# Two-layer modulated convolution network with gated and per-head feed-forward blocks

A Trainium2 kernel in raw Bass, and a series of changes to it. Each change is traced through the code, then its result is given.

The kernel runs two layers, one `nc.Block()` each, over `TURNS` = 8 turns of 16 samples. In a turn the tensor engine writes convolutions and feed-forward products into eight PSUM banks, the scalar and vector engines split operands into high and low parts for float32r matmuls, and the sync queue moves the residual `res` and most other data. Between these, six `step`/`keep` pairs build the next turn's composed filters, and layer 1's opening turn also runs the stages of an edge network (`net_products`/`net_values`) in the same two banks as that layer's steps, `cbanks`. Layer 1's first filters are built by a "bridge" in layer 0's last turn. Counted semaphores such as `S.kept`, `S.lifted`, `S.seed`, `S.z_ready` and `B.out_done` order all cross-engine uses.

## The inputs

The reference program's inputs, by name, type and shape:

~~~text
x: float32 [128, 32, 512]
cond_512: float32 [128, 64]
L0_cond_weights: float32 [4, 32, 32, 3]
L0_cond_biases: float32 [4, 32]
L0_cond_mod_w: float32 [4, 32, 64]
L0_cond_mod_b: float32 [4, 32]
L0_ffn_w_gate_up: float32 [2752, 512]
L0_ffn_w_down: float32 [512, 1376]
L1_cond_weights: float32 [4, 32, 32, 3]
L1_cond_biases: float32 [4, 32]
L1_cond_mod_w: float32 [4, 32, 64]
L1_cond_mod_b: float32 [4, 32]
L1_ffn_up: float32 [16, 32, 128]
L1_ffn_down: float32 [16, 128, 32]
L1_ffn_perm: int32 [512]
~~~

## The kernel

This version passes the check below. Parts that the changes do not touch are left out, as marked.

~~~python
from contextlib import ExitStack
import numpy as np
import concourse.bass as bass
from concourse import mybir
F32 = mybir.dt.float32
F32R = mybir.dt.float32r
I32 = mybir.dt.int32
ALU = mybir.AluOpType
ACT = mybir.ActivationFunctionType
BATCH, CH, LEN = 128, 32, 512
P = 128
J = 4
NBLK = LEN // J
STYLE = 64
KT = 3
LAYERS = 4
SCALE = float(1.0 / np.sqrt(CH * KT ** 2))
EPS = 1e-8
BLUR = [0.125, 0.375, 0.375, 0.125]
TB = 16
TOK = TB * CH
TURNS = BATCH // TB
GB = 4
GROUPS = BATCH // GB
SUBS = TB // GB
HB = TB // 2
HN = HB * CH
INNER = NBLK - 2
TQ, TL, TU = 5, 7, 9
WINDOWS = 3 * J
FF = 1376
FCH = [(c, min(P, FF - c)) for c in range(0, FF, P)]
NF = len(FCH)
HEADS, HM = 16, 128
HPQ = P // CH
SEG = 3
NX, N1, NY, NZ, NV, NVB = 12, 10, 17, 14, 12, 9
A0, A1, A2, A3, D3, D1, S2, S3 = range(8)
NTAB = 8
# ... lines 40 to 49 left out
class Sems:
    def __init__(self, ctx, nc, L):
        def sem(name):
            return ctx.enter_context(nc.semaphore(f"{name}_{L}"))
# ... lines 54 to 100 left out
E_DMAS = J * J
STEPS = 6
STEP_SQ, STEP_SUMS, STEP_TAB, STEP_A4 = 11, 12, 25, 26
STEP_LIFT = 36
STEP_STYLED = 47
# ... lines 106 to 126 left out
def build(nc, d, out):
    x1_dram = nc.dram_tensor("x1_scratch", [BATCH, CH, J, NBLK], F32, kind="Internal").ap()
    x_of = [d["x0"], x1_dram]
    y_of = [x1_dram, out]
    a4_dram = [nc.dram_tensor(f"a4_rows_{L}", [BATCH, CH], F32, kind="Internal").ap() for L in range(2)]
    edge_dram = [nc.dram_tensor(f"edge_rows_{L}", [2 * SEG, J, GROUPS, GB, CH], F32, kind="Internal").ap()
                 for L in range(2)]
    MM = nc.tensor.matmul
    V = nc.vector
    with ExitStack() as top:
        def sb(name, shape, dt=F32, c=top):
            return c.enter_context(nc.sbuf_tensor(name, shape, dt))
        bank = [top.enter_context(nc.psum_tensor(f"bank{i}", [P, 512], F32)) for i in range(8)]
        sems = [Sems(top, nc, L) for L in range(2)]
        zeroed = top.enter_context(nc.semaphore("zeroed"))
        pick_in = top.enter_context(nc.semaphore("pick_in"))
        zeros_ready = top.enter_context(nc.semaphore("zeros_ready"))
        pick_ready = top.enter_context(nc.semaphore("pick_ready"))
# ... lines 145 to 190 left out
        class Link:
            def __init__(self, eng, vec):
                self.eng, self.vec, self.done = eng, vec, 0
            def __call__(self, ins):
                self.done += 1
                ins.then_inc(self.vec, 1)
                self.eng.wait_ge(self.vec, self.done)
            def at(self, step):
                assert self.done == step, (self.done, step)
        def load_styles(sp, L):
            S = sems[L]
# ... lines 202 to 204 left out
        def load_lifts(sp, L):
            S = sems[L]
# ... lines 207 to 210 left out
        N_STYLE, N_LIFT = 4, 8
        def load_a4(q, L, t):
            q.dma_start(a4[:], a4_dram[L].rearrange("b o -> (b o)")[bass.ds(t * TOK, TOK)]
                        .partition_broadcast(KT * CH)).then_inc(sems[L].a4_in, 16)
# ... lines 215 to 239 left out
        def style_factors_1(dve, L, link, b):
            S = sems[L]
# ... lines 242 to 254 left out
        def style_factors_2(dve, L, link, b):
            S = sems[L]
# ... lines 257 to 270 left out
        def style_factors_3(dve, L, link, b):
            S = sems[L]
# ... lines 273 to 294 left out
        def step(pe, L, t, n, banks):
            S = sems[L]
            a, b = banks
            hh, st = divmod(n, 3)
            if n > 0:
                pe.wait_ge(S.kept, STEPS * t + n)
            if st == 0:
                pe.wait_ge(S.seed, 4 * t + 2 * (hh + 1))
                MM(a[:, 0:HN], lift1[:, 0:P], r0, start=True, stop=True)
                last = MM(a[0:CH, HN:2 * HN], lift1[:, P:P + CH], r0, start=True, stop=True)
            if st == 1:
                la, lb = (x.rearrange("p a b -> p (a b)") for x in (lift2a[:], lift2b))
                for c0, at in ((0, 0), (3 * CH, HN)):
                    MM(a[:, at:at + HN], la[:, c0:c0 + P], h1a[:], start=True, stop=False)
                    last = MM(a[:, at:at + HN], lb[:, c0:c0 + P], h1b, start=False, stop=True)
            if st == 2:
                MM(a[:, 0:HN], lift3b[:, 0:P], h2b[:], start=True, stop=True)
                MM(a[:, HN:2 * HN], lift3a[:, 0:P], h2a[:], start=True, stop=False)
                MM(a[:, HN:2 * HN], lift3b[:, P:2 * P], h2b[:], start=False, stop=True)
                last = MM(b[0:CH, 0:HN], lift3a[:, P:P + CH], h2a[:], start=True, stop=True)
            last.then_inc(S.lifted, 1)
        def first_matrix(dve, L, t, hh):
            S = sems[L]
            f = tab[0:KT * CH, A3, bass.ds(t * TB + hh * HB, HB)].unsqueeze(2).to_broadcast([KT * CH, HB, CH])
            w = w4[:].unsqueeze(1).to_broadcast([KT * CH, HB, CH])
            V.tensor_tensor(r0.rearrange("p (b o) -> p b o", b=HB), w, f, ALU.mult).then_inc(S.seed, 1)
            dve.wait_ge(S.a4_in, 16 * t + 16)
            dve.wait_ge(S.seed, 4 * t + 2 * hh + 1)
            V.tensor_tensor(r0, r0, a4[:, hh * HN:(hh + 1) * HN], ALU.mult).then_inc(S.seed, 1)
        def keep(dve, L, t, n, banks):
            S = sems[L]
            a, b = banks
            hh, st = divmod(n, 3)
            dve.wait_ge(S.lifted, STEPS * t + n + 1)
            if st == 2 and not (isinstance(t, int) and t == 0 and hh == 0):
                dve.wait_ge(S.e_in[1 - hh], 16 * E_DMAS * t + 16 * E_DMAS * hh)
            tiles = {0: ((h1a[:], a, 0, P), (h1b, a, HN, CH)),
                     1: ((h2a[:], a, 0, P), (h2b[:], a, HN, P)),
                     2: ((h3[:, 0, :], a, 0, P), (h3[:, 1, :], a, HN, P), (h3[0:CH, 2, :], b, 0, CH))}[st]
            for dst, src, at, m in tiles:
                f = tab[0:m, (A2, A1, A0)[st], bass.ds(t * TB + hh * HB, HB)].unsqueeze(2).to_broadcast([m, HB, CH])
                last = V.tensor_tensor(dst.rearrange("p (b o) -> p b o", b=HB),
                                       src[0:m, at:at + HN].rearrange("p (b o) -> p b o", b=HB), f, ALU.mult)
            last.then_inc(S.kept, 1)
            if n == 0:
                first_matrix(dve, L, t, 1)
        def net_tiles(steps, one, two, ta, bd, e, banks, net_in):
            G = steps.groups
            wide = G * SEG
            def view(t, n):
                return t[:, 0:wide * n].rearrange("p (g s n) -> p g s n", g=G, s=SEG)
            return {"nx": view(one, NX), "n1": view(two, N1), "ny": view(one, NY), "nz": view(two, NZ),
                    "nv": view(one, NV), "nvb": view(two, NVB), "ta": ta, "view": view,
                    "no": ta[:, 0:SEG * G * J].rearrange("p (s j g) -> p s g j", s=SEG, j=J),
                    "bd": bd.rearrange("p (l n) -> p l n", n=P),
                    "e": e.rearrange("p (r s n) -> p r s n", r=2, s=SEG),
                    "steps": steps, "banks": banks, "net_in": net_in}
        def net_products(pe, L, T, stage):
            S = sems[L]
            bd, at = T["bd"], T["steps"]
            G = at.groups
# ... lines 356 to 364 left out
            if stage == 1:
                pe.wait_ge(S.net_in, T["net_in"])
                pe.wait_ge(S.vec, at.x)
                for c, (g0, gn) in enumerate(at.one_chunks):
                    taps(cols(banks[c], gn, N1), 0, range(KT), [win("nx", g0, gn, k, N1) for k in range(KT)])
            if stage == 2:
                pe.wait_ge(S.vec, at.one)
                for c, (g0, gn) in enumerate(at.one_chunks):
                    taps(cols(banks[2 * c], gn, 9), 1, (0, 2), [win("n1", g0, gn, 1, 9), win("n1", g0, gn, 0, 9)])
# ... lines 374 to 388 left out
        def net_values(dve, L, T, link, stage):
            S = sems[L]
            at = T["steps"]
            G = at.groups
# ... lines 393 to 410 left out
            if stage == 0:
                link.at(at.before)
                if L == 0:
                    dve.wait_ge(S.net_in, 32)
                else:
                    dve.wait_ge(sems[0].ends_kept, at.g0 + G)
# ... lines 417 to 457 left out
            if stage == 5:
# ... lines 459 to 462 left out
                link.at(at.edge)
        def net_left(pe, L, T, stage):
            at = T["steps"]
            pe.wait_ge(sems[L].vec, (at.x, at.one, at.y, at.v, at.o, at.edge)[stage])
        def store_edges(sp, L, T, stored):
            at = T["steps"]
            sp.wait_ge(sems[L].vec, at.edge)
            G = at.groups
# ... lines 471 to 485 left out
        def load_res(sp, L, t, s, res):
            NR = res.shape[1]
            x_rows = x_of[L].rearrange("b c j n -> (b c) (j n)")
            sp.dma_start(res[:, s % NR, :], x_rows[bass.ds(t * TOK + s * P, P), :]).then_inc(sems[L].res_in[s % NR], 16)
        def store_out(sp, L, t, s, res):
            NR = res.shape[1]
            y_rows = y_of[L].rearrange("b c j n -> (b c) (j n)")
            sp.wait_ge(sems[L].out_ready, SUBS * t + s + 1 + OUT0)
            sp.dma_start(y_rows[bass.ds(t * TOK + s * P, P), :], res[:, s % NR, :]).then_inc(sems[L].out_done[s % NR], 16)
        def reload_res(sp, L, t, s, res):
            NR = res.shape[1]
            if L == 0:
                sp.wait_ge(sems[L].ends_kept, SUBS * t + s + 1)
            sp.wait_ge(sems[L].out_done[s % NR], 16 * (SUBS // NR * t + s // NR + 1))
            load_res(sp, L, *((t, s + NR) if s + NR < SUBS else (t + 1, s + NR - SUBS)), res)
        def sync_turn(sp, L, t, res, edges=None):
            S = sems[L]
            NR = res.shape[1]
# ... lines 504 to 514 left out
        def convolve(pe, L, t, zero_rows=None):
            S = sems[L]
# ... lines 517 to 533 left out
            if zero_rows is not None:
                pe.wait_ge(S.rows_in, 16 * J * t + 16 * J)
                for g in range(SUBS):
                    MM(bank[g][:, :], pick[:], rows[:, g, :], start=False, stop=True).then_inc(S.conv_ready, 1)
        def three(dst, w_hi, w_lo, m_hi, m_lo, first, final):
            MM(dst, w_hi, m_hi, start=first, stop=False)
# ... lines 540 to 545 left out
        def z_high_parts(act, L, t, z_hi):
            for g in range(SUBS):
                act.wait_ge(sems[L].conv_ready, SUBS * t + g + 1)
                nc.scalar.activation(z_view(z_hi, g), z_bank(g), ACT.Copy).then_inc(sems[L].z_high, 1)
        def z_low_parts(dve, L, t, z_hi, z_lo):
            for g in range(SUBS):
                dve.wait_ge(sems[L].z_high, SUBS * t + g + 1)
                V.tensor_tensor(z_view(z_lo, g), z_bank(g), z_view(z_hi, g).bitcast(F32),
                                ALU.subtract).then_inc(sems[L].z_ready, 1)
        def add_residual(dve, L, t, res, banks, end=None):
            S = sems[L]
            NR = res.shape[1]
# ... lines 558 to 565 left out
        with ExitStack() as ctx:
            S, N = sems
# ... lines 568 to 588 left out
            with ExitStack() as pre:
# ... lines 590 to 593 left out
                T = net_tiles(NetSteps(0, GROUPS, STEP_STYLED, 0), before_rows[:], two, ta, bd, e,
# ... lines 595 to 606 left out
            N_GU = len(pieces)
# ... lines 608 to 611 left out
            BRIDGE = {1: {1: ("style", 0)}, 2: {1: ("style", 1)}, 3: {1: ("style", 2)}, 4: {1: ("net", 1)},
# ... lines 613 to 615 left out
            NT = (GROUPS // 2) * SEG
# ... lines 617 to 624 left out
            with nc.Block() as block:
                @block.sync
                def _(sp):
                    load_styles(sp, 0)
                    sp.dma_start(pick_raw, d["pick"]).then_inc(pick_in, 16)
                    load_lifts(sp, 0)
                    sp.dma_start(xe1[:], d["xe0"]).then_inc(S.net_in, 16)
                    sp.dma_start(T["bd"], d["bd"][0]).then_inc(S.net_in, 16)
                    sp.wait_ge(S.vec, STEP_A4)
                    sp.dma_start(a4_dram[0], a4t[:]).then_inc(S.a4_out, 16)
                    sp.wait_ge(S.a4_out, 16)
                    sp.wait_ge(pick_ready, 1)
                    load_a4(sp, 0, 0)
                    sp.wait_ge(S.vec, STEP_STYLED)
                    load_x(sp, 0, 0)
                    sp.wait_ge(zeroed, 2)
                    for hh in range(2):
                        sp.wait_ge(S.kept, 3 * (hh + 1))
                        spread(sp, 0, hh)
                    store_edges(sp, 0, T, 1)
                    load_rows(sp, 0, 0)
                    sp.wait_ge(S.piece_lo, len(pieces))
                    for s in range(2):
                        load_res(sp, 0, 0, s, res)
                    with sp.Fori(0, TURNS - 1) as t:
                        sync_turn(sp, 0, t, res)
                    t = TURNS - 1
                    sp.wait_ge(S.conv_ready, SUBS * TURNS)
                    load_styles(sp, 1)
                    load_lifts(sp, 1)
                    sp.dma_start(T1["bd"], d["bd"][1]).then_inc(N.net_in, 16)
                    sp.wait_ge(N.vec, STEP_A4)
                    sp.dma_start(a4_dram[1], a4t[:]).then_inc(N.a4_out, 16)
                    sp.wait_ge(N.a4_out, 16)
                    load_a4(sp, 1, 0)
                    load_x(sp, 1, 0)
                    store_edges(sp, 1, T1, 1)
                    load_rows(sp, 1, 0)
                    sp.wait_ge(N.kept, 3)
                    spread(sp, 1, 0)
                    sp.wait_ge(S.second_ready, NF * TURNS)
                    x_rows = x_of[0].rearrange("b c j n -> (b c) (j n)")
                    sp.dma_start(res_end[:], x_rows[t * TOK + 2 * P:(t + 1) * TOK, :]
                                 .rearrange("(s p) n -> p s n", p=P)).then_inc(S.res_end_in, 16)
                    sp.wait_ge(N.kept, 6)
                    spread(sp, 1, 1)
                    for s in range(SUBS):
                        store_out(sp, 0, t, s, res if s < 2 else res_end)
                @block.gpsimd
                def _(pool):
                    for i, (src, hi, lo) in enumerate(pieces):
                        if i == 2:
                            nc.gpsimd.memset(taps_e[:, 0:J - 1, :], 0.0).then_inc(zeroed, 1)
                            nc.gpsimd.memset(taps_e[:, 2 * J + 1:3 * J, :], 0.0).then_inc(zeroed, 1)
                        raw = places[i % 4][0:hi.shape[0], 0:hi.shape[1]]
                        pool.wait_ge(S.piece_hi, i + 1)
                        nc.gpsimd.tensor_tensor(lo, raw, hi.bitcast(F32), ALU.subtract).then_inc(S.piece_lo, 1)
                    def keep_ends(t, s, tile):
                        pool.wait_ge(S.out_ready, SUBS * t + s + 1 + OUT0)
                        tile = tile[:, s % 2, :].rearrange("p (j n) -> p n j", j=J)
                        ends = xe1[:, bass.ds(t * SUBS + s, 1), :, :]
                        for e, n0 in ((0, 0), (1, NBLK - 2)):
                            last = nc.gpsimd.tensor_copy(ends[:, 0, e, :].rearrange("p (n j) -> p n j", j=J),
                                                         tile[:, n0:n0 + 2, :])
                        last.then_inc(S.ends_kept, 1)
                    with pool.Fori(0, TURNS - 1) as t:
                        for s in range(SUBS):
                            keep_ends(t, s, res)
                    for s in range(SUBS):
                        keep_ends(TURNS - 1, s, res if s < 2 else res_end)
                @block.tensor
                def _(pe):
# ... lines 697 to 731 left out
                    def bridge_left(c):
                        for kind, n in BRIDGE.get(c, {}).values():
# ... lines 734 to 737 left out
                            if kind == "step":
                                pe.wait_ge(N.kept, n + 1)
                    def turn(t, more):
                        pe.wait_ge(S.out_ready, SUBS * t + OUT0)
                        if more:
                            step(pe, 0, t + 1, 0, (bank[4], bank[5]))
                        pe.wait_ge(S.z_ready, SUBS * t + SUBS)
                        for c in range(NF):
                            if more and 2 <= c <= STEPS:
                                pe.wait_ge(S.kept, STEPS * t + STEPS + c)
                            if not more:
                                bridge_left(c - 1)
                                gate_up(t, c, lambda: bridge(t, c, 0))
                            else:
                                gate_up(t, c)
                            other = pair(c + 1)
                            if c >= 1:
                                pe.wait_ge(S.mul_done, NF * t + c)
                            if more and 1 <= c < STEPS:
                                step(pe, 0, t + 1, c, other)
                            if not more:
                                bridge(t, c, 1)
                            if c == 1 and more:
                                pe.wait_ge(S.kept, STEPS * t + STEPS + 1)
                            if c >= 1:
                                down(t, c - 1)
                        down(t, NF - 1)
                        pe.wait_ge(S.mul_done, NF * t + NF)
                        if more:
                            convolve(pe, 0, t + 1)
                        else:
                            convolve(pe, 1, 0)
# ... lines 770 to 775 left out
                    net_products(pe, 0, T, 1)
                    step(pe, 0, 0, 2, first)
                    step(pe, 0, 0, 3, first)
                    net_products(pe, 0, T, 2)
                    step(pe, 0, 0, 4, first)
                    step(pe, 0, 0, 5, first)
                    net_products(pe, 0, T, 3)
                    net_products(pe, 0, T, 4)
# ... lines 784 to 789 left out
                    pe.wait_ge(S.piece_lo, len(pieces))
                    with pe.Fori(0, TURNS - 1) as t:
                        turn(t, True)
                    turn(TURNS - 1, False)
                @block.scalar
                def _(act):
                    def load_piece(i):
                        src, hi, lo = pieces[i]
                        act.dma_start(places[i % 4][0:hi.shape[0], 0:hi.shape[1]], src).then_inc(S.piece_in[i % 4], 16)
                    for i in range(4):
                        load_piece(i)
                    act.wait_ge(pick_in, 16)
                    nc.scalar.activation(pick[:], pick_raw, ACT.Copy).then_inc(pick_ready, 1)
                    style_root(act, 0)
                    for i, (src, hi, lo) in enumerate(pieces):
                        act.wait_ge(S.piece_in[i % 4], 16 * (i // 4 + 1))
                        nc.scalar.activation(hi, places[i % 4][0:hi.shape[0], 0:hi.shape[1]],
                                             ACT.Copy).then_inc(S.piece_hi, 1)
                        if i >= 1 and i + 3 < len(pieces):
                            act.wait_ge(S.piece_lo, i)
                            load_piece(i + 3)
                    act.wait_ge(zeroed, 1)
                    nc.scalar.activation(zero_rows, taps_e[CH:CH + 2 * SEG, 0, :], ACT.Copy).then_inc(zeros_ready, 1)
                    def turn(t, more):
                        if more:
                            act.wait_ge(S.seed, 4 * t + 4)
                            load_a4(act, 0, t + 1)
                        z_high_parts(act, 0, t, z_hi)
                        for c in range(NF):
                            m = FCH[c][1]
                            act.wait_ge(S.first_ready, NF * t + c + 1)
                            if c >= 2:
                                act.wait_ge(S.hid_ready, NF * t + c - 1)
                            nc.scalar.activation(hid[0:m, c % 2, :], pair(c)[0][0:m, :], ACT.Silu).then_inc(S.act_done, 1)
                            if not more and c == 2:
                                style_root(act, 1)
                    with act.Fori(0, TURNS - 1) as t:
                        turn(t, True)
                    turn(TURNS - 1, False)
                    act.wait_ge(S.second_ready, NF * TURNS)
                    for dst, src in ((prow_i[:], d["perm_row"].partition_broadcast(P)), (pcol_i[:], d["perm_col"]),
                                     (posrow[:], d["pos_row"].partition_broadcast(P)), (poscol[:], d["pos_col"])):
                        act.dma_start(dst, src).then_inc(N.piece_in[1], 16)
                    act.dma_start(stage[:], d["up"]).then_inc(N.piece_in[0], 16)
                    act.dma_start(bd_1[:], d["bd"][1]).then_inc(N.net_in, 16)
                    act.dma_start(hd[:], d["hd"]).then_inc(N.piece_in[2], 16)
                @block.vector
                def _(dve):
                    link = Link(dve, S.vec)
                    style_factors_1(dve, 0, link, bank[0])
                    style_factors_2(dve, 0, link, bank[1])
                    style_factors_3(dve, 0, link, bank[2])
                    first = (bank[4], bank[5])
                    dve.engine_nop().then_inc(S.out_ready, OUT0)
                    first_matrix(dve, 0, 0, 0)
                    style_factors_4(dve, 0, link)
                    keep(dve, 0, 0, 0, first)
                    net_values(dve, 0, T, link, 0)
                    keep(dve, 0, 0, 1, first)
                    net_values(dve, 0, T, link, 1)
                    keep(dve, 0, 0, 2, first)
                    keep(dve, 0, 0, 3, first)
                    keep(dve, 0, 0, 4, first)
                    net_values(dve, 0, T, link, 2)
                    keep(dve, 0, 0, 5, first)
                    for n in range(3, 6):
                        net_values(dve, 0, T, link, n)
                    next_link = Link(dve, N.vec)
                    def bridge(c, place):
# ... lines 859 to 865 left out
                        if kind == "net":
                            net_values(dve, 1, T1, next_link, n)
                        if kind == "step":
                            if n == 0:
                                first_matrix(dve, 1, 0, 0)
                            keep(dve, 1, 0, n, bridge_banks(c, n))
                    def hidden(t, c, m):
                        k = c % 2
# ... lines 874 to 877 left out
                        V.tensor_tensor(hid_lo[0:m, k, :], hid[0:m, k, :], hid_hi[0:m, k, :].bitcast(F32),
                                        ALU.subtract).then_inc(S.hid_ready, 1)
                    def turn(t, more):
                        if more:
                            first_matrix(dve, 0, t + 1, 0)
                        z_low_parts(dve, 0, t, z_hi, z_lo)
                        if more:
                            keep(dve, 0, t + 1, 0, (bank[4], bank[5]))
                        for c in range(NF):
                            m = FCH[c][1]
                            if not more:
                                bridge(c, 0)
                            dve.wait_ge(S.act_done, NF * t + c + 1)
                            dve.wait_ge(S.second_ready, NF * t + c + 1)
                            V.tensor_tensor(hid[0:m, c % 2, :], hid[0:m, c % 2, :], pair(c)[1][0:m, :],
                                            ALU.mult).then_inc(S.mul_done, 1)
                            dve.wait_ge(S.mul_done, NF * t + c + 1)
                            hidden(t, c, m)
                            other = pair(c + 1)
                            if more and 1 <= c < STEPS:
                                keep(dve, 0, t + 1, c, other)
                            if not more:
                                bridge(c, 1)
                        add_residual(dve, 0, t, res, bank[4:8], None if more else res_end)
                    with dve.Fori(0, TURNS - 1) as t:
                        turn(t, True)
                    turn(TURNS - 1, False)
        with ExitStack() as ctx:
            B, S = sems
            sb("second_tiles", [P, second_bytes // 4], F32, ctx)
            res = sb("res1", [P, SUBS, TOK], F32, ctx)
            wide = (GROUPS // 2) * SEG
            one, two, ta = (sb(f"net_{n}_1", [P, w], F32, ctx)[:] for n, w in
                            (("one", wide * NY), ("two", wide * NZ), ("ta", wide * NZ)))
            e = sb("net_e_1", [GROUPS // 2 * J, 2 * SEG * P], F32R, ctx)[:]
            z_hi = sb("z_hi_1", [P, J, TOK], F32R, ctx)
            z_lo = sb("z_lo_1", [P, J, TOK], F32R, ctx)
            NH = 2 * HPQ
            STEP_AT = {0: 1, 2: 2, 6: 3, 9: 4, 13: 5}
            hid = sb("hid1", [P, NH, TOK], F32, ctx)
            tp = sb("tp", [3 * CH, NH, TOK], F32R, ctx)
            warm = sb("warm", [P, 1], F32, ctx)
            y_hi = sb("y_hi", [P, J, TOK], F32R, ctx)
            y_lo = sb("y_lo", [P, J, TOK], F32R, ctx)
            cbanks = (bank[6], bank[7])
            T2 = net_tiles(NetSteps(GROUPS // 2, GROUPS // 2, T1["steps"].edge, T1["steps"].p_end),
                           one, two, ta, bd_1[:], e, {1: cbanks[1:2], 2: cbanks, 3: cbanks, 4: cbanks[1:2],
                                                 5: cbanks[0:1]}, 32)
            NET_AT = {1: 1, 5: 2, 9: 3, 13: 4, 15: 5}
            STEP_AT_FIRST = {2: 1, 3: 2, 7: 3, 11: 4, 14: 5}
            obanks = (bank[0], bank[1], bank[6], bank[7])
            with nc.Block() as block:
                @block.sync
                def _(sp):
                    for s in range(2):
                        sp.wait_ge(B.out_done[s], 16 * (2 * TURNS))
                    for s in range(SUBS):
                        load_res(sp, 1, 0, s, res)
                    sync_turn(sp, 1, 0, res, T2)
                    with sp.Fori(1, TURNS - 1) as t:
                        sync_turn(sp, 1, t, res)
                    for s in range(SUBS):
                        store_out(sp, 1, TURNS - 1, s, res)
                    for s in range(SUBS):
                        sp.wait_ge(S.out_done[s], 16 * TURNS)
                @block.gpsimd
                def _(pool):
                    G = nc.gpsimd
                    for i in range(4):
                        h = slice(4 * i, 4 * i + 4)
                        pool.wait_ge(S.piece_hi, i + 1)
                        low = slice(2 * CH, 3 * CH)
                        G.tensor_tensor(up[low, h, :], stage[low, h, :], up_part[low, h, :].bitcast(F32),
                                        ALU.subtract).then_inc(S.piece_lo, 1)
                    pool.wait_ge(S.piece_in[1], 16 * 4)
                    pool.wait_ge(S.piece_lo, 4)
                    G.tensor_copy(pcol[:], pcol_i[:]).then_inc(S.onehot, 1)
                    pool.wait_ge(S.onehot, 1)
                    for j in range(J):
                        G.tensor_scalar(scatter[:, j, :], posrow[:], pcol[:, j:j + 1], None, ALU.is_equal).then_inc(S.onehot, 1)
                @block.tensor
                def _(pe):
                    def permute(t, q):
                        if q >= 2:
                            pe.wait_ge(S.t_ready, HEADS * t + HPQ * (q - 1))
                        dst = bank[q % 2][:, :]
                        for j in range(J):
                            w = gather[:, j, P * q:P * (q + 1)]
                            MM(dst, w, z_hi[:, j, :], start=(j == 0), stop=False)
                            last = MM(dst, w, z_lo[:, j, :], start=False, stop=(j == J - 1))
                        last.then_inc(S.perm_ready, 1)
                    def head_up(t, h):
                        pe.wait_ge(S.t_ready, HEADS * t + h + 1)
                        if h >= 2:
                            pe.wait_ge(S.act_done, HEADS * t + h - 1)
                        MM(bank[2 + h % 2][:, :], up[:, h, :], tp[:, h % NH, :],
                           start=True, stop=True).then_inc(S.first_ready, 1)
                    def heads_down(t, q):
                        pe.wait_ge(S.act_done, HEADS * t + HPQ * (q + 1))
                        if q >= 2:
                            pe.wait_ge(S.y_ready, J * t + q - 1)
                        for r in range(HPQ):
                            h = HPQ * q + r
                            last = MM(bank[4 + q % 2][CH * r:CH * (r + 1), :], hd[:, h, :], hid[:, h % NH, :],
                                      start=True, stop=True)
                        last.then_inc(S.sum_ready, 1)
                    def turn(t, more, first=False):
                        pe.wait_ge(S.out_ready, SUBS * t + OUT0)
                        if more and not first:
                            step(pe, 1, t + 1, 0, cbanks)
                        pe.wait_ge(S.z_ready, SUBS * t + SUBS)
                        if first:
                            pe.wait_ge(S.gathers, 1 + J)
                        permute(t, 0)
                        permute(t, 1)
                        if first:
                            step(pe, 1, t + 1, 0, cbanks)
                        if first:
                            pe.wait_ge(S.up_high, 4)
                            pe.wait_ge(S.piece_lo, 4)
                            pe.wait_ge(S.piece_in[2], 16)
                        for h in range(HEADS + 2):
                            if h < HEADS:
                                head_up(t, h)
                            if h in (3, 7):
                                permute(t, 2 + h // 4)
                            steps = STEP_AT_FIRST if first else STEP_AT
                            if first and (h in NET_AT or h in steps):
                                pe.wait_ge(S.kept, STEPS + 1 + sum(a < h for a in steps))
                                net_left(pe, 1, T2, sum(a < h for a in NET_AT))
                            if more and h in steps:
                                step(pe, 1, t + 1, steps[h], cbanks)
                            if first and h in NET_AT:
                                net_products(pe, 1, T2, NET_AT[h])
                            if h >= 5 and h % 4 == 1:
                                heads_down(t, (h - 5) // 4)
                        if more:
                            pe.wait_ge(S.kept, STEPS * t + 2 * STEPS)
                        if first:
                            net_left(pe, 1, T2, 5)
                            pe.wait_ge(S.onehot, 1 + J)
                        for qs in (range(J - 1), range(J - 1, J)):
                            for s in range(SUBS):
                                for q in qs:
                                    if s == 0:
                                        pe.wait_ge(S.y_ready, J * t + q + 1)
                                    MM(obanks[s][:, :], y_hi[:, q, P * s:P * (s + 1)], scatter[:, q, :],
                                       start=(q == 0), stop=False)
                                    last = MM(obanks[s][:, :], y_lo[:, q, P * s:P * (s + 1)], scatter[:, q, :],
                                              start=False, stop=(q == J - 1))
                                if q == J - 1:
                                    last.then_inc(S.acc_ready, 1)
                        if more:
                            pe.wait_ge(S.out_ready, SUBS * t + 2 + OUT0)
                            convolve(pe, 1, t + 1)
                    turn(0, True, True)
                    with pe.Fori(1, TURNS - 1) as t:
                        turn(t, True)
                    turn(TURNS - 1, False)
                def split_high(act, t, h):
                    src = bank[h // HPQ % 2][CH * (h % HPQ):CH * (h % HPQ + 1), :]
                    if h % HPQ == 0:
                        act.wait_ge(S.perm_ready, J * t + h // HPQ + 1)
                    if h >= NH:
                        act.wait_ge(S.first_ready, HEADS * t + h - NH + 1)
                    if h % 2 == 0:
                        nc.scalar.activation(tp[2 * CH:3 * CH, h % NH, :], src, ACT.Copy)
                    nc.scalar.activation(tp[0:CH, h % NH, :], src, ACT.Copy).then_inc(S.t_high, 1)
                def split_low(dve, t, h):
                    src = bank[h // HPQ % 2][CH * (h % HPQ):CH * (h % HPQ + 1), :]
                    high = tp[0:CH, h % NH, :].bitcast(F32)
                    dve.wait_ge(S.t_high, HEADS * t + h + 1)
                    last = V.tensor_tensor(tp[CH:2 * CH, h % NH, :], src, high, ALU.subtract)
                    if h % 2 == 1:
                        last = V.tensor_copy(tp[2 * CH:3 * CH, h % NH, :], high)
                    last.then_inc(S.t_ready, 1)
                @block.scalar
                def _(act):
                    for s in range(2):
                        act.wait_ge(B.out_done[s], 16 * (2 * TURNS))
                    def split_up():
                        act.wait_ge(S.piece_in[0], 16)
                        for i in range(4):
                            h = slice(4 * i, 4 * i + 4)
                            nc.scalar.activation(up_part[2 * CH:3 * CH, h, :], stage[2 * CH:3 * CH, h, :],
                                                 ACT.Copy).then_inc(S.piece_hi, 1)
                            nc.scalar.activation(up[0:2 * CH, h, :], stage[0:2 * CH, h, :], ACT.Copy).then_inc(S.up_high, 1)
                    def turn(t, more, first=False):
                        if more:
                            act.wait_ge(S.seed, 4 * t + 4)
                            load_a4(act, 1, t + 1)
                        nc.scalar.activation(warm[:], bias[:, 0:1], ACT.Gelu)
                        z_high_parts(act, 1, t, z_hi)
                        if first:
                            split_up()
                        for h in range(HPQ):
                            split_high(act, t, h)
                        for h in range(HEADS + 2):
                            if h < HEADS:
                                act.wait_ge(S.first_ready, HEADS * t + h + 1)
                                if h >= NH:
                                    act.wait_ge(S.sum_ready, J * t + h // HPQ - 1)
                                nc.scalar.activation(hid[:, h % NH, :], bank[2 + h % 2][:, :], ACT.Gelu).then_inc(S.act_done, 1)
                            if h + HPQ < HEADS:
                                split_high(act, t, h + HPQ)
                            if h >= 5 and h % 4 == 1:
                                q = (h - 5) // 4
                                act.wait_ge(S.sum_ready, J * t + q + 1)
                                nc.scalar.activation(y_hi[:, q, :], bank[4 + q % 2][:, :], ACT.Copy).then_inc(S.y_high, 1)
                    turn(0, True, True)
                    with act.Fori(1, TURNS - 1) as t:
                        turn(t, True)
                    turn(TURNS - 1, False)
                @block.vector
                def _(dve):
                    link = Link(dve, S.vec)
                    for s in range(2):
                        dve.wait_ge(B.out_done[s], 16 * (2 * TURNS))
                    link.done = T1["steps"].edge
                    dve.engine_nop().then_inc(S.out_ready, OUT0)
                    dve.wait_ge(S.piece_in[1], 16 * 4)
                    V.tensor_copy(prow[:], prow_i[:]).then_inc(S.gathers, 1)
                    dve.wait_ge(S.gathers, 1)
                    for j in range(J):
                        V.tensor_scalar(gather[:, j, :], prow[:], poscol[:, j:j + 1], None, ALU.is_equal).then_inc(S.gathers, 1)
                    def turn(t, more, first=False):
                        if more and not first:
                            first_matrix(dve, 1, t + 1, 0)
                        z_low_parts(dve, 1, t, z_hi, z_lo)
                        if first:
                            first_matrix(dve, 1, t + 1, 0)
                            net_values(dve, 1, T2, link, 0)
                        if more and not first:
                            keep(dve, 1, t + 1, 0, cbanks)
                        for h in range(HPQ):
                            split_low(dve, t, h)
                        if first:
                            keep(dve, 1, t + 1, 0, cbanks)
                        for h in range(HEADS + 2):
                            steps = STEP_AT_FIRST if first else STEP_AT
                            if more and h in steps:
                                keep(dve, 1, t + 1, steps[h], cbanks)
                            if first and h in NET_AT:
                                net_values(dve, 1, T2, link, NET_AT[h])
                            if h + HPQ < HEADS:
                                split_low(dve, t, h + HPQ)
                            if h >= 5 and h % 4 == 1:
                                q = (h - 5) // 4
                                dve.wait_ge(S.y_high, J * t + q + 1)
                                V.tensor_tensor(y_lo[:, q, :], bank[4 + q % 2][:, :], y_hi[:, q, :].bitcast(F32),
                                                ALU.subtract).then_inc(S.y_ready, 1)
                        add_residual(dve, 1, t, res, obanks)
                    turn(0, True, True)
                    with dve.Fori(1, TURNS - 1) as t:
                        turn(t, True)
                    turn(TURNS - 1, False)
def layouts(x, cond_512, w, perm, L1_ffn_up, L1_ffn_down, L0_ffn_w_gate_up, L0_ffn_w_down):
    f = np.float32
# ... lines 1136 to 1139 left out
    a["cond"] = cond_512.T
    per = {k: [] for k in ("modw", "modb", "bias", "wio", "bd", "lift1", "w2r", "lift3a", "lift3b", "w4")}
    for weights, biases, mod_w, mod_b in w:
        per["modw"].append(np.tile(mod_w.transpose(2, 0, 1), (1, 1, J)))
        per["modb"].append(np.tile(mod_b.T, (J, 1)))
        per["bias"].append(np.tile(biases.T, (GB, 1)))
        per["wio"].append(weights.transpose(2, 0, 3, 1))
        bd = np.zeros((P, LAYERS * KT, P), f)
        for l in range(LAYERS):
            for k in range(KT):
                m = weights[l, :, :, k] if l == 1 else weights[l, :, :, k].T
                for g in range(GB):
                    bd[g * CH:(g + 1) * CH, l * KT + k, g * CH:(g + 1) * CH] = m
        per["bd"].append(bd)
        lift1 = np.zeros((KT, CH, TQ, CH), f)
        for k4 in range(KT):
# ... lines 1156 to 1158 left out
        per["w2r"].append(np.tile(weights[1].transpose(1, 2, 0), (J, 1, 1)))
# ... lines 1160 to 1188 left out
    a["up"] = np.tile(L1_ffn_up.transpose(1, 0, 2), (3, 1, 1))
# ... lines 1190 to 1195 left out
def kernel(x, cond_512, L0_cond_weights, L0_cond_biases, L0_cond_mod_w, L0_cond_mod_b, L0_ffn_w_gate_up,
# ... lines 1197 to 1208 left out
    for name, v in arrays.items():
        v = np.ascontiguousarray(v)
        ins[f"in_{name}"] = v
        d[name] = nc.dram_tensor(f"in_{name}", v.shape, mybir.dt.from_np(v.dtype), kind="ExternalInput").ap()
    out = nc.dram_tensor("out_y", [BATCH, CH, J, NBLK], F32, kind="ExternalOutput").ap()
# ... lines 1214 to 1218 left out
~~~

## The check

Each version is built for the chip and then run in the instruction-level simulator with its race detector on. The run must end, and the outputs must be finite and agree with the reference within bounds. A version can fail by a data race (a PSUM bank conflict among them), a semaphore race, a deadlock, NaN or inf, wrong values, a read of memory that it has not written, or a refusal by the build. The simulator fills memory that was never written with NaN and refuses most reads of bytes that still belong to an earlier tile.

## Change 1, to the kernel above

~~~diff
--- before.py
+++ after.py
@@ -923,8 +923,8 @@
             T2 = net_tiles(NetSteps(GROUPS // 2, GROUPS // 2, T1["steps"].edge, T1["steps"].p_end),
                            one, two, ta, bd_1[:], e, {1: cbanks[1:2], 2: cbanks, 3: cbanks, 4: cbanks[1:2],
                                                  5: cbanks[0:1]}, 32)
-            NET_AT = {1: 1, 5: 2, 9: 3, 13: 4, 15: 5}
-            STEP_AT_FIRST = {2: 1, 3: 2, 7: 3, 11: 4, 14: 5}
+            NET_AT = {1: 1, 4: 2, 9: 3, 13: 4, 15: 5}
+            STEP_AT_FIRST = {0: 1, 2: 2, 6: 3, 11: 4, 14: 5}
             obanks = (bank[0], bank[1], bank[6], bank[7])
             with nc.Block() as block:
                 @block.sync
@@ -983,15 +983,13 @@
                         last.then_inc(S.sum_ready, 1)
                     def turn(t, more, first=False):
                         pe.wait_ge(S.out_ready, SUBS * t + OUT0)
-                        if more and not first:
+                        if more:
                             step(pe, 1, t + 1, 0, cbanks)
                         pe.wait_ge(S.z_ready, SUBS * t + SUBS)
                         if first:
                             pe.wait_ge(S.gathers, 1 + J)
                         permute(t, 0)
                         permute(t, 1)
-                        if first:
-                            step(pe, 1, t + 1, 0, cbanks)
                         if first:
                             pe.wait_ge(S.up_high, 4)
                             pe.wait_ge(S.piece_lo, 4)
@@ -1084,15 +1082,12 @@
                                 q = (h - 5) // 4
                                 act.wait_ge(S.sum_ready, J * t + q + 1)
                                 nc.scalar.activation(y_hi[:, q, :], bank[4 + q % 2][:, :], ACT.Copy).then_inc(S.y_high, 1)
-                    turn(0, True, True)
-                    with act.Fori(1, TURNS - 1) as t:
+                    with act.Fori(0, TURNS - 1) as t:
                         turn(t, True)
                     turn(TURNS - 1, False)
                 @block.vector
                 def _(dve):
                     link = Link(dve, S.vec)
-                    for s in range(2):
-                        dve.wait_ge(B.out_done[s], 16 * (2 * TURNS))
                     link.done = T1["steps"].edge
                     dve.engine_nop().then_inc(S.out_ready, OUT0)
                     dve.wait_ge(S.piece_in[1], 16 * 4)
@@ -1101,18 +1096,15 @@
                     for j in range(J):
                         V.tensor_scalar(gather[:, j, :], prow[:], poscol[:, j:j + 1], None, ALU.is_equal).then_inc(S.gathers, 1)
                     def turn(t, more, first=False):
-                        if more and not first:
+                        if more:
                             first_matrix(dve, 1, t + 1, 0)
                         z_low_parts(dve, 1, t, z_hi, z_lo)
                         if first:
-                            first_matrix(dve, 1, t + 1, 0)
                             net_values(dve, 1, T2, link, 0)
-                        if more and not first:
+                        if more:
                             keep(dve, 1, t + 1, 0, cbanks)
                         for h in range(HPQ):
                             split_low(dve, t, h)
-                        if first:
-                            keep(dve, 1, t + 1, 0, cbanks)
                         for h in range(HEADS + 2):
                             steps = STEP_AT_FIRST if first else STEP_AT
                             if more and h in steps:
~~~

The change issues layer 1's first `step`, `first_matrix` and `keep` earlier in the opening turn, moves entries of `NET_AT` and `STEP_AT_FIRST`, drops the vector engine's `B.out_done` waits, and runs the scalar engine's turn 0 inside its loop. Two things are to be checked: whether `cbanks` are drained before each new `step` or `net_products` writes them, and whether `up` is filled and `S.up_high` reaches 4.

`step` 0 waits for `S.seed` 6. The increment to 6 follows `a4_in` 32, hence the scalar queue's `load_a4`, which stands behind that engine's `B.out_done` waits of 256. Layer 0's residual adds over `bank[4:8]` precede those stores. In the head loop every use of `cbanks` waits for `S.kept` at 7 plus the steps at lower heads, and `net_left` waits for the lower net stages. Heads 1, 4, 9, 13, 15 and 0, 2, 6, 11, 14 share none, so the banks are drained before each write.

The four `S.up_high` increments stand in `split_up`, called under `if first:`. `with act.Fori(0, TURNS - 1) as t:` calls `turn(t, True)`, and the last call is `turn(TURNS - 1, False)`; `first` is False in both, so the count stays 0.

The tensor engine stops at `pe.wait_ge(S.up_high, 4)`, ahead of `head_up` 0. The scalar engine therefore waits for `S.first_ready` 1. The vector engine, in `keep` 1 at head 0, waits for `S.lifted` 8 with 7 given. Gpsimd waits for `S.piece_hi` 1, also raised in `split_up`. Nothing can move.

Verdict: it deadlocks.

Result: the version deadlocked.

~~~text
DeadlockException: Deadlock detected!
simulate(): machine quiescent with 19 timeline(s) still parked — deadlock:
  core 0 I-2992: parked on SemWait { wait: SyncWait { sync_type: semaphore, id: 178, ant_name: Some("kept_1"), wait_mode: sem_ge_imm, wait_value: Some(9), wait_reg: None }, receive_overhead_ns: 0 }
  core 0 I-3230: parked on SemWait { wait: SyncWait { sync_type: semaphore, id: 158, ant_name: Some("piece_hi_1"), wait_mode: sem_ge_imm, wait_value: Some(1), wait_reg: None }, receive_overhead_ns: 35 }
  core 0 I-3232: parked on DeviceAcquire { device: Engine { engine: Pool, component: WAIT_STAGE }, role: OTHER, parts: DeviceParts { mask: 65535, mode: 0 } }
  core 0 I-3234: parked on DeviceAcquire { device: Engine { engine: Pool, component: WAIT_STAGE }, role: OTHER, parts: DeviceParts { mask: 65535, mode: 0 } }
[cut]
~~~

## Change 2, to the kernel above

~~~diff
--- before.py
+++ after.py
@@ -923,8 +923,8 @@
             T2 = net_tiles(NetSteps(GROUPS // 2, GROUPS // 2, T1["steps"].edge, T1["steps"].p_end),
                            one, two, ta, bd_1[:], e, {1: cbanks[1:2], 2: cbanks, 3: cbanks, 4: cbanks[1:2],
                                                  5: cbanks[0:1]}, 32)
-            NET_AT = {1: 1, 5: 2, 9: 3, 13: 4, 15: 5}
-            STEP_AT_FIRST = {2: 1, 3: 2, 7: 3, 11: 4, 14: 5}
+            NET_AT = {1: 1, 4: 2, 9: 3, 13: 4, 15: 5}
+            STEP_AT_FIRST = {0: 1, 2: 2, 6: 3, 11: 4, 14: 5}
             obanks = (bank[0], bank[1], bank[6], bank[7])
             with nc.Block() as block:
                 @block.sync
~~~

The change moves net stage 2 from head 5 to head 4 and steps 1, 2 and 3 to heads 0, 2 and 6 in the opening turn of layer 1. Two things are to be checked: whether the `S.kept` and `net_left` waits still protect `cbanks` in the new interleaving, and whether tensor and vector engines reach each `step` and `keep` in an order free of circular waits.

Every use of `cbanks` in the head loop stands behind `pe.wait_ge(S.kept, STEPS + 1 + sum(a < h for a in steps))` and a `net_left`. At heads 0, 1, 2, 4, 6, 9, 11, 13, 14, 15 the counts asked of `S.kept` are 7, 8, 8, 9, 9, 10, 10, 11, 11, 12, and the net stages asked are 0, 0, 1, 1, 2, 2, 3, 3, 4, 4. The two dictionaries share no head, so each write follows the reads of all earlier steps and stages.

The vector engine takes `keep` and `net_values` at the same heads, in the same order. At head h the tensor engine first needs `S.t_ready` h + 1, from a `split_low` done four heads earlier or before the loop, and `S.act_done` h - 1, from an earlier head's Gelu. So `keep` 1 at head 0 needs `head_up` 0, `S.kept` 7 and net stage 0 in front of `step` 1; `keep` 0, net stage 0 and four `split_low` calls precede the vector engine's loop. `step` 3 needs `S.seed` 8, given by the `first_matrix` at the end of `keep` 0. `keep` 2's `S.e_in[1]` wait of 256 is for the `spread(sp, 1, 1)` that the sync queue issues in layer 0's block, ahead of its last stores. `keep` 5, with its `S.e_in[0]` wait, stays at head 14. No wait closes a circle.

Verdict: it passes the check.

Result: the version passed the check.

## Change 3, to the kernel above

~~~diff
--- before.py
+++ after.py
@@ -1091,8 +1091,6 @@
                 @block.vector
                 def _(dve):
                     link = Link(dve, S.vec)
-                    for s in range(2):
-                        dve.wait_ge(B.out_done[s], 16 * (2 * TURNS))
                     link.done = T1["steps"].edge
                     dve.engine_nop().then_inc(S.out_ready, OUT0)
                     dve.wait_ge(S.piece_in[1], 16 * 4)
@@ -1101,7 +1099,7 @@
                     for j in range(J):
                         V.tensor_scalar(gather[:, j, :], prow[:], poscol[:, j:j + 1], None, ALU.is_equal).then_inc(S.gathers, 1)
                     def turn(t, more, first=False):
-                        if more and not first:
+                        if more:
                             first_matrix(dve, 1, t + 1, 0)
                         z_low_parts(dve, 1, t, z_hi, z_lo)
                         if first:
~~~

The change drops the vector engine's waits on `B.out_done` and lets the `first_matrix` call ahead of `z_low_parts` run in the opening turn of layer 1 too. Two things are to be checked: whether the tiles the vector engine writes are clear of `res` and `res_end` bytes still being stored, and whether `S.seed` counts and `r0` contents match what each `step` and `load_a4` expects.

The scalar engine keeps its own `B.out_done` waits of 256 ahead of `z_high_parts`. `z_low_parts` waits for `S.z_high`, so the vector engine's writes from there on follow the stores. Ahead of it come `prow`, `gather` and `r0`, none of them opened in layer 1's context; layer 0's turns also fill `r0` while they store. What decides is `r0`.

`S.seed` stands at 4 after layer 0's block. The opening turn now calls `first_matrix(dve, 1, t + 1, 0)` under `if more:`, and again under `if first:`. The first call writes `r0` (5), waits for 5, and multiplies `r0` by `a4` in place (6). The second call overwrites `r0` with no wait for 6. Between them `z_low_parts` waits only on `S.z_high`, which no increment to 6 precedes. Two writes of `r0` are thus unordered, a data race.

A second fault follows: `step` 0 waits for `S.seed` 6, already given by the first call, and can read `r0` during the rewrite. It stands behind two `permute` calls of eight matmuls each, so the vector engine's own write is met first.

Verdict: it fails with a data race.

Result: the version failed with a data race.

~~~text
RaceCondition: Single-core race (core 0)
WRITE(r0_h1b) without proper synchronization with prior op WRITE(r0_h1b) which is DVE instruction #669, but this WRITE is only synchronized with DVE instructions through #668.
Prior Instruction I-4336 : DVE TensorTensor wait:S[seed_1]>=5 out=[dt.float32@r0_h1b_set:[[256, 96], [1, 256]]] in=[dt.float32@r0_h1b_set:[[256, 96], [1, 256]], dt.float32@a4_set:[[512, 96], [1, 256]]] op=AluOpType.mult  update:S[seed_1]++1
Current Instruction I-4345 : DVE TensorTensor out=[dt.float32@r0_h1b_set:[[256, 96], [1, 256]]] in=[dt.float32@w4_set:[[32, 96], [0, 8], [1, 32]], dt.float32@tab_set+400:[[512, 96], [1, 8], [0, 32]]] op=AluOpType.mult  update:S[seed_1]++1
~~~

## Change 4, to the kernel above

~~~diff
--- before.py
+++ after.py
@@ -983,15 +983,13 @@
                         last.then_inc(S.sum_ready, 1)
                     def turn(t, more, first=False):
                         pe.wait_ge(S.out_ready, SUBS * t + OUT0)
-                        if more and not first:
+                        if more:
                             step(pe, 1, t + 1, 0, cbanks)
                         pe.wait_ge(S.z_ready, SUBS * t + SUBS)
                         if first:
                             pe.wait_ge(S.gathers, 1 + J)
                         permute(t, 0)
                         permute(t, 1)
-                        if first:
-                            step(pe, 1, t + 1, 0, cbanks)
                         if first:
                             pe.wait_ge(S.up_high, 4)
                             pe.wait_ge(S.piece_lo, 4)
~~~

The change has the tensor engine issue `step` 0 in layer 1's opening turn before its `z_ready` wait and the first two `permute` calls, instead of after them. Two things are to be checked: whether the `S.seed` count that `step` awaits can be reached without later tensor-engine work, and whether `cbanks` are free at that point and keep the step's result until `keep` reads it.

`step(pe, 1, t + 1, 0, cbanks)` waits for `S.seed` 4 + 2 = 6. Layer 0's bridge leaves 4, two from each `first_matrix`. Increments 5 and 6 come from `first_matrix(dve, 1, t + 1, 0)`, directly behind `z_low_parts`. Those need `S.z_high`, which the scalar engine gives from the banks of `convolve(pe, 1, 0)`, issued in layer 0's last turn. Increment 6 also needs `a4_in` 32: 16 from `load_a4(sp, 1, 0)` and 16 from the scalar queue's load, issued once `S.seed` is 4. No `permute` or head stands in that chain, so the wait is met.

The vector engine reaches that `first_matrix` behind its `B.out_done` waits of 256, so layer 0's stores, and the residual adds over `bank[4:8]` whose results they carry, are finished before `step` 0 writes bank 6. The `permute` calls behind it write banks 0 and 1, and `head_up` writes banks 2 and 3. The next write to `cbanks` is `net_products` at head 1, behind `S.kept` 7, which `keep` 0 alone raises from 6. The step's result therefore survives until it is read.

Verdict: it passes the check.

Result: the version passed the check.
